# A change to a kernel

A Trainium2 kernel in raw Bass. Each change is traced through the code before it is run; then its result is given, and at the end why.

## The inputs

From the reference program:

~~~python
kernel_name = 'mk_vit_tower_d1_tok_img1024_r4_d0eb12'
~~~

The reference program's inputs, by name, type and shape:

~~~text
x: float32 [8, 3, 256, 256]
L0_tok_scharr: float32 [2, 1, 3, 3]
L0_attn_Wq: float32 [256, 256]
L0_attn_bq: float32 [256]
L0_attn_Wk: float32 [256, 256]
L0_attn_bk: float32 [256]
L0_attn_Wv: float32 [256, 256]
L0_attn_bv: float32 [256]
L0_attn_Wp: float32 [16, 16]
L0_ffn_ln_gamma: float32 [256]
L0_ffn_ln_beta: float32 [256]
L0_ffn_fc1_q: int32 [256, 1024]
L0_ffn_fc1_scales: float32 [2, 1024]
L0_ffn_fc1_bias: float32 [1024]
L0_ffn_fc2_q: int32 [1024, 256]
L0_ffn_fc2_scales: float32 [8, 256]
L0_ffn_fc2_bias: float32 [256]
~~~

## The kernel

This version passes the check below. Parts that the changes do not touch are left out, as marked.

~~~python
import concourse.bass as bass
from concourse import mybir
from contextlib import ExitStack
def vit_tower_kernel(nc, x, scharr, Wq, bq, Wk, bk, Wv, bv, Wp, ln_gamma, ln_beta,
                     fc1_q, fc1_scales, fc1_bias, fc2_q, fc2_scales, fc2_bias, out):
    fp32 = mybir.dt.float32
    fp32r = mybir.dt.float32r
    i32 = mybir.dt.int32
    ALU = mybir.AluOpType
    ACT = mybir.ActivationFunctionType
    AX = mybir.AxisListType
    P = 128
    B, C, N, E = x.shape
    NT = N // P
    KE = E // P
    D = Wp.shape[0]
    HEADS = E // D
# ... lines 18 to 20 left out
    PAIRS = B // 2
    COLS = 2 * N
    EPS = 1e-5
    GRAY = (0.2989, 0.587, 0.114)
    Q_SCALE = float(D) ** -0.5
    SPLIT = 3 * D
    HALF = P // 2
    HROWS = 27
    NCOL = HALF + SPLIT
    UNITS = HEADS // 2
# ... lines 31 to 36 stand in the diff
    PBUF = 11
    OBUF = 6
    KB = 1024
    base = (nc.sbuf_base + 63) // 64 * 64
    def at(name, kb, shape, dt):
        size = 4
        for n in shape[1:]:
            size *= n
        assert base + int(kb * KB) + size <= nc.sbuf_usable_end, name
        return nc.alloc_sbuf_tensor_at(name, shape, dt, offset=base + int(kb * KB))
    hid = at("hid", 0, [P, PAIRS, NT, 2, E], fp32)
    ident = at("ident", 16, [P, P], fp32)
# ... lines 49 to 91 left out
    halo_b = at("halo_b", 97.25, [HROWS, NT, 2, P], fp32r)
# ... lines 93 to 99 left out
    wqk_h = at("wqk_h", 127.25, [P, KE, 3 * E], fp32r)
    wqk_l = at("wqk_l", 133.25, [P, KE, 3 * E], fp32r)
    bv2 = at("bv2", 139.25, [P, NT, E], fp32)
# ... lines 103 to 113 stand in the diff
    absd = at("absd", 163, [P, NT, COLS], fp32)
    band = at("band", 167, [P, 3, 2, HALF], fp32)
    wv_src = at("wv_src", 170, [P, KE, E], fp32)
# ... lines 117 to 136 left out
    qk_dram = nc.dram_tensor("qk_parts", [PAIRS, 2, 2, E, COLS], fp32).ap()
# ... lines 138 to 143 left out
    with ctx:
        def sem(name):
            return ctx.enter_context(nc.semaphore(name))
        bank = [ctx.enter_context(nc.psum_tensor(f"bank{r}", [P, COLS], fp32)) for r in range(8)]
        p2 = bank[3:7]
        av = bank[7]
# ... lines 150 to 156 stand in the diff
        s_x = [sem(f"x_loaded{r}") for r in range(XBUF)]
        s_wraw = sem("ffn_weights_loaded")
        s_small = sem("small_loaded")
        s_masks = sem("masks_ready")
        s_ident = sem("identity_ready")
# ... lines 162 to 164 left out
        s_border = sem("gray_borders_zeroed")
        s_pick = sem("pick_ready")
        s_band = sem("band_ready")
        s_halo_g = sem("halo_split")
        s_halo_b = sem("halo_bands_ready")
# ... lines 170 to 176 stand in the diff
        s_gray = sem("gray_summed")
        s_grayh = sem("gray_high_ready")
        s_glv = sem("gray_low_by_vector")
        s_glp = sem("gray_low_by_pool")
        s_edges = sem("edges_added")
# ... lines 182 to 189 stand in the diff
        s_ent = sem("ring_filled")
        s_done = sem("ring_freed")
        s_neg = sem("neg_rows_copied")
# ... lines 193 to 216 left out
        turns = []
        for p in range(-1, PAIRS):
            if p + 1 < PAIRS:
# ... lines 220 to 251 stand in the diff
            b, i = s // UNITS, s % UNITS
            if i in (3, 7) and b + 1 < B:
                return (b + 1, i // 4)
        def out_after(s):
            b, i = s // UNITS - 1, s % UNITS
            if b >= 0 and i in ((3, 5) if b < B - 1 else (3, 4)):
                return (b, i // 4 if b == B - 1 else (i - 3) // 2)
# ... lines 259 to 264 left out
        for key in turns:
# ... lines 266 to 283 left out
        drained = {key: n for n, key in enumerate(key for key in entries if key[0] != "neg")}
        ebank, before, held = {}, {}, {}
        wide = max(n for n, key in enumerate(entries) if key[0] == "head") + 1
        for n, key in enumerate(entries):
# ... lines 288 to 303 left out
        def wait_room(eng, *keys):
            used = sorted((before[key] for key in keys if before[key]), key=lambda key: entry[key])
            for kind in (True, False):
# ... lines 307 to 322 stand in the diff
            def load_x(b):
                if b >= XBUF:
                    eng.wait_ge(s_gray, b - XBUF + 1)
                eng.dma_start(xr[:, b % XBUF], x[b].rearrange("c (t p) w -> p c t w", p=P)).then_inc(s_x[b % XBUF], 16)
            def store_qk(p, i):
                op, m = QKV[i]
                wait_read(eng, ("qkv", p, i))
                for part, src in enumerate((qk_h, qk_l)):
                    eng.dma_start(qk_dram[p, op, part, m * P:(m + 1) * P, :], src[:, i, :].bitcast(fp32)).then_inc(s_store[i], 16)
            def load_qk(p, m, k):
                r = p % 2
                op, slot, v = k // 6, k // 2 % 3, k % 2
                part = ((0, 1, 0), (0, 0, 1))[op][slot]
                dst = (qs, ks)[op]
                first = HALF * v + slot
                src = qk_dram[p, op, part, m * P:(m + 1) * P, :].rearrange("(u v d) t -> v d u t", v=2, d=D)[v]
                eng.dma_start(dst[first:first + SPLIT - 2:3, r, m * 4:(m + 1) * 4, :].bitcast(fp32), src).then_inc(s_load[r][m], 16)
# ... lines 340 to 342 left out
            def load_ffn(layer, part):
                q, sc, tiles = ((fc1_q, fc1_scales, KE), (fc2_q, fc2_scales, FT))[layer]
                lo, hi = (part % 2) * tiles // 2, (part % 2 + 1) * tiles // 2
                n = KE * F // tiles
                if part < 2:
                    src = q.rearrange("(k p) n -> p k n", p=P)[:, lo:hi]
                    eng.dma_start(wraw[:, lo * n:hi * n].rearrange("p (k n) -> p k n", k=hi - lo), src).then_inc(s_wraw, 16)
                else:
                    src = sc[lo:hi].rearrange("(a g) n -> a (g n)", a=1).broadcast_to([P, (hi - lo) * n])
# ... lines 352 to 369 stand in the diff
            for dst, src in ((gamma, ln_gamma), (beta, ln_beta), (b1col, fc1_bias)):
                eng.dma_start(dst[:], src.rearrange("(m p) -> p m", p=P), allow_slow_non_contiguous=True).then_inc(s_small, 16)
# ... lines 372 to 381 stand in the diff
                    load_qk(0, m, k)
            for i in range(4):
# ... lines 384 to 390 stand in the diff
            for i in range(4):
                store_qk(2, i)
            stored(1, 1)
# ... lines 394 to 397 left out
            wait_filled(eng, ("qkv", PAIRS - 1, 0))
# ... lines 399 to 402 left out
            for s in range(SLOTS):
                for p in (2, 3):
                    first = UNITS * (2 * p - 3) + 4
# ... lines 406 to 427 left out
        def _(eng):
            chain = [0]
            def link(ins):
# ... lines 431 to 436 stand in the diff
            for r in range(3):
                for q in (0, HALF):
                    half = masks[q:q + HALF, r]
                    eng.affine_select(out=half, in_=half, compare_op=ALU.not_equal, fill=1.0,
                                      base=1 - r, pattern=[[-1, HALF]], channel_multiplier=1).then_inc(s_masks, 1)
            eng.wait_ge(s_masks, 6)
            eng.affine_select(out=ident[:], in_=ident[:], compare_op=ALU.not_equal, fill=1.0,
                              base=0, pattern=[[-1, P]], channel_multiplier=1).then_inc(s_ident, 1)
# ... lines 445 to 449 left out
            for part in range(3):
                eng.affine_select(out=halo_m[:], in_=halo_m[:], compare_op=ALU.not_equal, fill=1.0,
                                  base=-9 * part, pattern=[[-3, 3], [-1, 3]], channel_multiplier=1).then_inc(s_halom, 1)
                eng.wait_ge(s_halom, 4 + part)
            link(eng.memset(mhalf[:], -0.5))
# ... lines 455 to 469 stand in the diff
                                   base=0, pattern=[[-D, HPT], [0, D]], channel_multiplier=1))
            eng.affine_select(out=diag, in_=diag, compare_op=ALU.is_ge, fill=0.0,
                              base=D - 1, pattern=[[D, HPT], [0, D]], channel_multiplier=-1).then_inc(s_diag, 1)
            def gray_high(b):
                eng.wait_ge(s_gray, b + 1)
                eng.tensor_scalar(gray_h[:, (b // 2) % 2, :, b % 2, 1:E + 1], gray[:, b % 2], 1.0, 0.0, ALU.mult, ALU.add).then_inc(s_grayh, 1)
            def gray_low(b):
                p = b // 2
                eng.wait_ge(s_grayh, b + 1)
                if p >= 2:
                    wait_filled(eng, ("tok", p - 2, 3))
                eng.tensor_tensor(gray_l[:, p % 2, :, b % 2, 1:E + 1], gray[:, b % 2],
                                  gray_h[:, p % 2, :, b % 2, 1:E + 1].bitcast(fp32), ALU.subtract).then_inc(s_glp, 1)
            def tok_rstd(p, t):
# ... lines 484 to 488 left out
                eng.tensor_tensor(shift_a[:, js], nmean_a[:, js], rstd[:, js], ALU.mult).then_inc(s_rstd, 1)
            def split_max(b, half):
                u = 2 * b + half
                wait_drained(eng, ("head", UNITS * b + 4 * half + 3, 1))
                if u >= 1:
                    wait_entry(eng, ("neg", (u - 1) // 2, (u - 1) % 2))
                src = negmax[:, b % 2, half * 4:(half + 1) * 4].rearrange("p u v t -> p v t u")
                hi, lo = ([negsplit[:, :, HALF * v + 4 * part:HALF * v + 4 * part + 4] for v in range(2)] for part in range(2))
# ... lines 497 to 502 left out
            def add_attention(b, t):
# ... lines 504 to 506 left out
                eng.tensor_tensor(h, h, att[:, u % 2, :], ALU.add).then_inc(s_h2, 1)
# ... lines 508 to 533 left out
            def residual(p, j):
                h = hid[:, p, j // 2, j % 2, :]
                link(eng.tensor_scalar(h, h, rplus[:, p, j:j + 1], nshift[:, p, j:j + 1], ALU.mult, ALU.add))
                eng.tensor_tensor(h, h, b2[:], ALU.add).then_inc(s_res, 1)
            def w1_step(i):
# ... lines 539 to 557 left out
                else:
                    h = slice((i - 4) * F // 2, (i - 3) * F // 2)
                    eng.tensor_tensor(w1_l[:, k, h], full[:, h], w1_h[:, k, h].bitcast(fp32), ALU.subtract).then_inc(s_w1r, 1)
            def w2_step(i):
# ... lines 562 to 565 left out
                if i == 0:
                    eng.wait_ge(s_wraw, 16 * 8)
                    link(eng.tensor_scalar(full, wraw[:, cols], -128.0, 0.5, ALU.add, ALU.mult))
                elif i in (1, 2):
                    h = slice((i - 1) * F // 2, i * F // 2)
                    link(eng.tensor_tensor(full[:, h], full[:, h], wscale[:, cols][:, h], ALU.mult))
                elif i == 3:
                    link(eng.tensor_scalar(w2h, full, 1.0, 0.0, ALU.mult, ALU.add))
# ... lines 574 to 584 stand in the diff
            gray_low(5)
            tok_rstd(2, 0)
            tok_rstd(2, 1)
            gray_low(6)
            gray_low(7)
# ... lines 590 to 623 left out
        def _(eng):
            chain = [0]
            def link(ins):
                chain[0] += 1
                ins.then_inc(s_dv, 1)
# ... lines 629 to 635 stand in the diff
                    eng.memset(g[:].rearrange("p a t b e -> p (a t b) e")[:, :, c:c + 1].bitcast(fp32), 0.0).then_inc(s_border, 1)
            eng.wait_ge(s_scharr, 16)
            eng.wait_ge(s_masks, 6)
            for dy in range(3):
                for k in range(2):
                    for dx in range(3):
                        w = s_all[:, 9 * k + 3 * dy + dx:9 * k + 3 * dy + dx + 1]
                        if dy == 0:
                            ins = eng.tensor_scalar(band[:, dx, k], masks[:, dy], w, None, ALU.mult)
# ... lines 645 to 650 left out
            eng.scalar_tensor_tensor(out=flat[2], in0=flat[0], scalar=0.5, in1=flat[1].bitcast(fp32),
                                     op0=ALU.mult, op1=ALU.subtract).then_inc(s_band, 1)
            def gray_add(b):
# ... lines 654 to 656 left out
                eng.scalar_tensor_tensor(out=g, in0=xr[:, b % XBUF, 2], scalar=GRAY[2], in1=g, op0=ALU.mult, op1=ALU.add).then_inc(s_gray, 1)
            def gray_low(b):
                p = b // 2
                eng.wait_ge(s_grayh, b + 1)
                eng.tensor_tensor(gray_l[:, p % 2, :, b % 2, 1:E + 1], gray[:, b % 2],
                                  gray_h[:, p % 2, :, b % 2, 1:E + 1].bitcast(fp32), ALU.subtract).then_inc(s_glv, 1)
            def halo_bands():
# ... lines 664 to 675 left out
                link(eng.scalar_tensor_tensor(out=halo_ws[:], in0=halo_wh[:].bitcast(fp32), scalar=is_high[:, 0:1],
                                              in1=halo_wl[:], op0=ALU.mult, op1=ALU.add))
                eng.wait_ge(s_border, 3)
                for half, col in enumerate((HALF - 1, 0)):
                    for k in range(2):
                        for t in range(NT):
                            dst = halo_b[:, t, half, HALF * k + col:HALF * k + col + 1]
                            eng.tensor_copy(dst, halo_ws[:, k, half:half + 1])
                for t in range(NT):
                    for k in range(2):
                        col = HALF * k + (HALF - 1) * (1 - t)
# ... lines 687 to 694 stand in the diff
            for op in range(2):
                eng.wait_ge(s_wt, op + 1)
                eng.tensor_copy(wtr[:, op], bank[op][:, :]).then_inc(s_wtc, 1)
            gray_add(3)
            eng.wait_ge(s_ident, 1)
            link(eng.tensor_reduce(picked[:], ident[:].rearrange("p (v c r u) -> p u v c r", v=2, c=8, r=2)[:, :, :, 0], AX.XY, ALU.add))
            eng.tensor_copy(pick[:], picked[:]).then_inc(s_pick, 1)
            def weights(op):
# ... lines 703 to 707 left out
                eng.scalar_tensor_tensor(out=wqk_l[:, :, cols], in0=folded, scalar=scale, in1=wqk_h[:, :, cols].bitcast(fp32),
                                         op0=ALU.mult, op1=ALU.subtract).then_inc(s_wready, 1)
                eng.wait_ge(s_fold, 3)
                eng.tensor_scalar(qk_bias[:, op], bank[0][:, KE * op:KE * (op + 1)], scale, None, ALU.mult).then_inc(s_wready, 1)
            def edges(p, t):
                wait_read(eng, ("tok", p, 2 * t))
                wait_read(eng, ("tok", p, 2 * t + 1))
                h = hid[:, p, t].rearrange("p b e -> p (b e)")
                eng.tensor_tensor(h, h, absd[:, t], ALU.add).then_inc(s_edges, 1)
# ... lines 717 to 723 left out
            def tok_moments(p, t):
                eng.wait_ge(s_edges, NT * p + t + 1)
                moments(hid[:, p], stats, mv, s_mv, (2 * t, 2 * t + 1))
            def xt_low(p, kf):
# ... lines 728 to 730 left out
                eng.tensor_tensor(l[:, kf], turn_bank(key)[:, :], h[:, kf].bitcast(fp32), ALU.subtract).then_inc(freed(key), 1)
            def qkv_out(p, i):
                key = ("qkv", p, i)
                if QKV[i] is None:
                    b = 2 * p + i - 4
                    wait_filled(eng, key)
                    for t in range(NT):
                        dst = vals[:, b, t, 0:HEADS * VW].rearrange("p (h v) -> p h v", v=VW)[:, :, 0:D]
                        src = turn_bank(key)[:, t * E:(t + 1) * E].rearrange("p (h d) -> p h d", d=D)
# ... lines 740 to 742 left out
                    ins.then_inc(freed(key), 1)
                else:
                    op, m = QKV[i]
                    eng.wait_ge(s_hi, 6 * p + 2 + i + 1)
                    eng.scalar_tensor_tensor(out=qk_l[:, i], in0=turn_bank(key)[:, :], scalar=qk_bias[:, op, m:m + 1],
                                             in1=qk_h[:, i].bitcast(fp32), op0=ALU.add, op1=ALU.subtract).then_inc(freed(key), 1)
            def largest(k):
                b, u = k // UNITS, k % UNITS
                if b >= 2 and u % 4 == 0:
                    eng.wait_ge(s_split, 2 * (b - 2) + u // 4 + 1)
                for v in range(2):
                    key = ("head", k, v)
                    wait_entry(eng, key)
                    eng.tensor_reduce(negmax[:, b % 2, u, v], entry_bank(key)[:, :].rearrange("p (t k) -> p t k", t=NT),
                                      AX.X, ALU.max, negate=True).then_inc(s_done, 1)
# ... lines 758 to 767 left out
            def copy_av(G):
                eng.wait_ge(s_av, G + 1)
                eng.tensor_copy(otr_of(G), av[:, 0:N]).then_inc(s_ot, 1)
# ... lines 771 to 783 left out
            def nt_parts(p, kf):
# ... lines 785 to 795 left out
                eng.tensor_scalar(ntf[:, kf], entry_bank(key)[:, :], gamma[:, kf:kf + 1], beta[:, kf:kf + 1], ALU.mult, ALU.add).then_inc(s_done, 1)
                wait_drained(eng, key)
                link(eng.tensor_copy(nt_h[:, p % 2, kf], ntf[:, kf]))
                eng.tensor_tensor(nt_l[:, p % 2, kf], ntf[:, kf], nt_h[:, p % 2, kf].bitcast(fp32), ALU.subtract).then_inc(s_nt, 1)
            def y_low(n):
                p, f = n // FT, n % FT
                eng.wait_ge(s_silu, n + 1)
                eng.tensor_tensor(y_l[:, p % 2, f], yf[:, n % 2], y_h[:, p % 2, f].bitcast(fp32), ALU.subtract).then_inc(s_y, 1)
            def add_residual(p, j):
# ... lines 805 to 809 left out
                eng.tensor_tensor(osb[:, h, b * E:(b + 1) * E], bank[4 + j][:, 0:E], hid[:, p, h, b, :], ALU.add).then_inc(s_osb, 1)
            edges(0, 0)
            tok_moments(0, 0)
            edges(0, 1)
# ... lines 814 to 822 stand in the diff
                    edges(p + 1, 0)
                if more:
                    if p == 0:
                        tok_moments(1, 0)
                        edges(1, 1)
                        tok_moments(1, 1)
                    for kf in range(KE):
                        xt_low(p, kf)
                    for i in range(2):
                        if ("tok", p + 1, i) in HEAD_AT:
                            largest(HEAD_AT["tok", p + 1, i])
                    if p:
# ... lines 835 to 852 stand in the diff
            for s in range(END):
                if s + AHEAD < SLOTS:
                    largest(s + AHEAD)
                if s in (SLOTS - 1, SLOTS + 1):
                    copy_av((s - 3) // 2)
                if out_after(s):
                    if out_after(s)[0] == B - 1:
                        y_low(out_after(s)[1])
                    scale_out(*out_after(s))
                for p, first in enumerate(LN_AT):
# ... lines 863 to 876 left out
                        add_residual(n // FT - 1, j)
            for j in range(4):
# ... lines 879 to 888 stand in the diff
                eng.wait_ge(s_x[b % XBUF], 16 * (b // XBUF + 1))
                if 2 <= b < 4:
                    eng.wait_ge(s_glv, b - 1)
                elif b >= 4:
                    eng.wait_ge(s_glp, b - 3)
                eng.activation(gray[:, b % 2], xr[:, b % XBUF, 0], ACT.Copy, scale=GRAY[0]).then_inc(s_gray0, 1)
            def gray_high(b):
                p = b // 2
                eng.wait_ge(s_gray, b + 1)
                if p >= 2:
                    wait_filled(eng, ("tok", p - 2, 3))
                eng.activation(gray_h[:, p % 2, :, b % 2, 1:E + 1], gray[:, b % 2], ACT.Copy).then_inc(s_grayh, 1)
            def edge(p, t):
                for half in range(2):
                    key = ("tok", p, 2 * t + half)
                    rows = slice(HALF * half, HALF * (half + 1))
                    wait_filled(eng, key)
                    eng.activation(hid[rows, p, t].rearrange("p b e -> p (b e)"), turn_bank(key)[0:HALF, :], ACT.Abs)
                    if p >= 1 and half == 0:
                        eng.wait_ge(s_edges, NT * (p - 1) + t + 1)
                    eng.activation(absd[rows, t], turn_bank(key)[HALF:P, :], ACT.Abs).then_inc(freed(key), 1)
            def tok_normalise(p, t):
                eng.wait_ge(s_rstd, NT * p + t + 1)
                if p >= 1 and t == 0:
                    wait_filled(eng, ("xt", p - 1, KE - 1))
# ... lines 914 to 917 left out
            def xt_high(p, kf):
                key = ("xt", p, kf)
                wait_filled(eng, key)
                if p == PAIRS - 1:
                    wait_filled(eng, ("tok", p, 3))
                elif p >= 1:
                    wait_filled(eng, ("qkv", p - 1, 5))
                eng.activation(norms_of(p)[0][:, kf], turn_bank(key)[:, :], ACT.Copy).then_inc(s_hi, 1)
            def qk_high(p, i):
# ... lines 927 to 931 left out
                eng.activation(qk_h[:, i], turn_bank(key)[:, :], ACT.Identity, bias=qk_bias[:, op, m:m + 1]).then_inc(s_hi, 1)
            def exp_head(n):
                eng.wait_ge(s_p2, n // 2 + 1)
                if n == 0:
                    eng.wait_ge(s_gray, B)
# ... lines 937 to 939 left out
            def neg_rows(b, half):
                key = ("neg", b, half)
                wait_entry(eng, key)
                if b >= 1:
                    eng.wait_ge(s_p2, UNITS * (b - 1) + 4 * (half + 1))
                eng.activation(negrow[:, half], entry_bank(key)[0:NCOL, 0:N], ACT.Copy).then_inc(s_neg, 1)
            def copy_av(G):
                eng.wait_ge(s_av, G + 1)
                if G == 0:
                    wait_read(eng, ("qkv", PAIRS - 1, 5))
                eng.activation(otr_of(G), av[:, 0:N], ACT.Copy).then_inc(s_ot, 1)
            def silu(n):
                p, f = n // FT, n % FT
                src = bank[F1_BANKS[n % 3]][:, :]
# ... lines 954 to 956 left out
                eng.activation(y_h[:, p % 2, f], src, ACT.Silu, bias=b1col[:, f:f + 1])
                if n >= 2:
                    eng.wait_ge(s_y, n - 1)
                eng.activation(yf[:, n % 2], src, ACT.Silu, bias=b1col[:, f:f + 1]).then_inc(s_silu, 1)
            gray_scale(0)
            gray_high(0)
            gray_scale(1)
# ... lines 964 to 970 stand in the diff
                edge(0, t)
            tok_normalise(0, 0)
            edge(1, 0)
            tok_normalise(0, 1)
            edge(1, 1)
            for p in range(PAIRS):
                more = p + 1 < PAIRS
                if more and p:
                    edge(p + 1, 0)
                for kf in range(KE):
# ... lines 981 to 997 stand in the diff
                        gray_high(2 * p + 5)
                if more:
# ... lines 1000 to 1013 left out
        def _(eng):
            def product(dst, pairs, more_after=False, first=True):
                steps = [(l, r) for (lh, ll), (rh, rl) in pairs for l, r in ((lh, rh), (ll, rh), (lh, rl))]
# ... lines 1017 to 1019 left out
            def tok(p, t):
                keys = [("tok", p, 2 * t + half) for half in range(2)]
                for key in keys:
                    wait_freed(eng, key)
                if t == 0:
                    if p == 0:
                        eng.wait_ge(s_glv, 2)
                    else:
                        eng.wait_ge(s_glp, 2 * p)
                dst = [turn_bank(key)[:, :].rearrange("p (b e) -> p b e", b=2) for key in keys]
                for dx in range(3):
                    for i, (w, g) in enumerate(((band_h, gray_h), (band_l, gray_h), (band_h, gray_l))):
                        for half in range(2):
                            rows = slice(HALF * half, HALF * (half + 1))
                            eng.matmul(dst[half], w[rows, dx].rearrange("p k j -> p (k j)"), g[rows, p % 2, t, :, dx:dx + E],
                                       start=dx == 0 and i == 0, stop=False)
                if p == 0:
                    return
                tok_halo(p, t)
# ... lines 1039 to 1052 stand in the diff
                if kf == 0:
                    eng.wait_ge(s_xn, NT * (p + 1))
                for b in range(2):
                    for t in range(NT):
                        c = (NT * b + t) * P
                        ins = eng.transpose(turn_bank(key)[:, c:c + P], xn[:, t, b, kf * P:(kf + 1) * P], ident[:])
                ins.then_inc(filled(key), 1)
            def qkv(p, i):
                key = ("qkv", p, i)
                xh, xl = norms_of(p)
                wait_freed(eng, key)
                if i == 0:
# ... lines 1065 to 1070 stand in the diff
                        ins = product(turn_bank(key)[:, t * E:(t + 1) * E],
                                      [((xh[:, kf, c:c + P], xl[:, kf, c:c + P]), (wqk_h[:, kf, 2 * E:], wqk_l[:, kf, 2 * E:]))
                                       for kf in range(KE)])
                else:
                    op, m = QKV[i]
                    c = op * E + m * P
                    ins = product(turn_bank(key)[:, :], [((wqk_h[:, kf, c:c + P], wqk_l[:, kf, c:c + P]), (xh[:, kf], xl[:, kf]))
                                                         for kf in range(KE)])
                ins.then_inc(filled(key), 1)
            def scores_by_query(k):
# ... lines 1081 to 1085 left out
                for t in range(NT):
                    for v in range(2):
                        rows = slice(HALF * v, HALF * v + SPLIT)
# ... lines 1089 to 1092 left out
            def scores_by_key(s):
# ... lines 1094 to 1096 left out
                if s == 0:
                    eng.wait_ge(s_pick, 1)
                    wait_drained(eng, [key for key in entries[:in_a] if ebank[key] == 3][-1])
                if u % 4 == 0:
                    wait_drained(eng, ("neg", b, u // 4))
                if s < 2:
                    for q in ((0,), (1, 2))[s]:
                        wait_read(eng, last_turns[q])
                if n >= 4:
                    eng.wait_ge(s_exp, n - 2)
                for v in range(2):
                    rows = slice(HALF * v, HALF * v + SPLIT)
                    eng.matmul(p2[(n + v) % 4][:, :].rearrange("p (t n) -> p t n", t=NT), pick[rows, u % 4:u % 4 + 1].broadcast_to([SPLIT, P]),
                               negrow[rows, u // 4].unsqueeze(1).broadcast_to([SPLIT, NT, N]), start=True, stop=False)
                for t in range(NT):
                    for v in range(2):
                        rows = slice(HALF * v, HALF * v + SPLIT)
# ... lines 1114 to 1116 left out
            def attend(G, t):
                b, g = G // 4, G % 4
                if t == 0:
# ... lines 1120 to 1122 left out
                    if G == 0:
                        eng.wait_ge(s_zero, 4)
                        wait_read(eng, last_turns[3])
                        for i in (4, 5):
                            wait_read(eng, ("qkv", PAIRS - 1, i))
# ... lines 1128 to 1135 left out
            def neg(b, half):
                key = ("neg", b, half)
                wait_room(eng, key)
                eng.wait_ge(s_split, 2 * b + half + 1)
# ... lines 1140 to 1175 left out
            def fc2(p, f, js=range(4)):
                eng.wait_ge(s_y, FT * p + f + 1)
                if f == 0 and p == 0:
                    eng.wait_ge(s_w2r, 4)
                    eng.wait_ge(s_exp, B * HEADS)
                    eng.wait_ge(s_ot, GROUPS)
                for j in js:
                    if f == 0 and p >= 1:
                        eng.wait_ge(s_osb, 4 * (p - 1) + j + 1)
                    rows = slice(j * P, (j + 1) * P)
                    ins = product(bank[4 + j][:, 0:E], [((y_h[:, p % 2, f, rows], y_l[:, p % 2, f, rows]), (w2_h[:, f], w2_l[:, f]))],
# ... lines 1187 to 1197 stand in the diff
                    for kf in range(KE):
                        c = (m * KE + kf) * P
                        ins = eng.transpose(bank[op][:, c:c + P], wsrc[:, op, kf, m * P:(m + 1) * P], ident[:])
# ... lines 1201 to 1216 left out
            def behind(*key):
                if key in NEG_AT:
                    neg(0, NEG_AT[key])
                if key in HEAD_AT:
                    scores_by_query(HEAD_AT[key])
            for p in range(PAIRS):
                more = p + 1 < PAIRS
                if more:
                    tok(p + 1, 0)
                    behind("tok", p + 1, 1)
                    if p == 0:
# ... lines 1228 to 1241 stand in the diff
            for s in range(END):
                if s % 2 == 0 and s + AHEAD < SLOTS:
                    scores_by_query(s + AHEAD)
                if s < SLOTS:
                    scores_by_key(s)
                if s % 2 == 1 and s + AHEAD < SLOTS:
# ... lines 1248 to 1254 stand in the diff
                if neg_after(s):
                    neg(*neg_after(s))
                if out_after(s):
# ... lines 1258 to 1277 left out
def kernel(**inputs):
# ... lines 1279 to 1284 left out
    for name in _INS:
        a = _np.ascontiguousarray(inputs[name])
        arrays[f"in_{name}"] = a
        args.append(nc.dram_tensor(f"in_{name}", a.shape, _mybir.dt.from_np(a.dtype), kind="ExternalInput").ap())
    args.append(nc.dram_tensor("out_0", (8, 256, 256), _mybir.dt.float32, kind="ExternalOutput").ap())
# ... lines 1290 to 1292 left out
~~~

## The check

Each version is built for the chip and then run in the instruction-level simulator with its race detector on. The run must end, and the outputs must be finite and agree with the reference within bounds. A version can fail by a data race, a semaphore race, a deadlock, NaN or inf, wrong values, a read of memory that it has not written, or a refusal by the build. The simulator fills memory that was never written with NaN and refuses most reads of bytes that still belong to an earlier tile.

## Change 1, to the kernel above

~~~diff
--- before.py
+++ after.py
@@ -31,6 +31,7 @@
     VW = D + 1
     OROWS = 32
     SLOTS = B * UNITS
+    WARM = 18
     AHEAD = 10
     GROUPS = B * 4
     XBUF = 4
@@ -103,11 +104,11 @@
     masks = at("masks", 141.25, [P, 3, HALF], fp32)
     qs = at("qs", 143, [P, 2, UNITS, COLS], fp32r)
     ks = at("ks", 175, [P, 2, UNITS, COLS], fp32r)
-    halo_x = at("halo_x", 143, [3 * NT * B, C, E], fp32)
-    halo_g = at("halo_g", 146, [3 * NT * B, E], fp32)
-    halo_h = at("halo_h", 147, [3 * NT * B, E], fp32r)
-    halo_l = at("halo_l", 148, [3 * NT * B, E], fp32r)
-    halo = at("halo", 191, [HROWS, NT, B, E], fp32r)
+    halo_x = at("halo_x", 143, [64, C, E], fp32)
+    halo_g = at("halo_g", 146, [64, E], fp32)
+    halo_h = at("halo_h", 147, [64, E], fp32r)
+    halo_l = at("halo_l", 148, [64, E], fp32r)
+    halo = at("halo", 191, [HROWS, 2, NT, 4, E], fp32r)
     wsrc = at("wsrc", 151, [P, 2, KE, E], fp32)
     wtr = at("wtr", 155, [P, 2, KE * E], fp32)
     gray = at("gray", 159, [P, 2, NT, E], fp32)
@@ -150,7 +151,7 @@
         s_scharr = sem("scharr_loaded")
         s_cleared = sem("cleared")
         s_halo_x = sem("halo_loaded")
-        s_halo = sem("halo_stacked")
+        s_halo = [sem("halo_stacked0"), sem("halo_stacked1")]
         s_wsrc = sem("wq_wk_loaded")
         s_wld = sem("wv_loaded")
         s_wpd = sem("wp_loaded")
@@ -170,7 +171,8 @@
         s_wt = sem("w_transposed")
         s_wtc = sem("w_transpose_copied")
         s_fold = sem("w_folded")
-        s_wready = sem("qkv_weights_ready")
+        s_wready = sem("qk_weights_ready")
+        s_wvready = sem("v_weights_ready")
         s_dv = sem("vector_chain")
         s_pl = sem("pool_chain")
         s_gray0 = sem("gray_begun")
@@ -182,8 +184,8 @@
         s_mv = sem("moments_ready")
         s_rstd = sem("rstd_ready")
         s_xn = sem("xn_ready")
-        s_fill = [sem(f"filled{r}") for r in range(4)]
-        s_free = [sem(f"freed{r}") for r in range(4)]
+        s_fill = [sem(f"filled{r}") for r in range(8)]
+        s_free = [sem(f"freed{r}") for r in range(8)]
         s_hi = sem("high_part_ready")
         s_store = [sem(f"qk_stored{i}") for i in range(4)]
         s_load = [[sem(f"qk_loaded{r}{m}") for m in range(KE)] for r in range(2)]
@@ -220,32 +222,40 @@
                 turns.extend(("tok", p + 1, i) for i in range(2 if p >= 0 else 4))
             if p >= 0:
                 if p + 1 < PAIRS:
-                    steps = [[("xt", p, kf) for kf in range(KE)], [("tok", p + 1, i) for i in (2, 3)]]
-                    for step in steps if p else steps[::-1]:
-                        turns.extend(step)
+                    if p == 0:
+                        turns.extend(("tok", 1, i) for i in (2, 3))
+                    turns.extend(("xt", p, kf) for kf in range(KE))
                 for i in range(6):
                     turns.append(("qkv", p, i))
+                    if i == 0 and 1 <= p < PAIRS - 1:
+                        turns.extend(("tok", p + 1, j) for j in (2, 3))
                     if (p, i) == XT_LAST:
                         turns.extend(("xt", p + 1, kf) for kf in range(KE))
         turn = {key: n for n, key in enumerate(turns)}
-        last_turns = [[key for key in turns if turn[key] % 4 == r][-1] for r in range(4)]
+        fold_over, heads_begin = turn["qkv", 0, 0], turn["tok", PAIRS - 1, 0]
+        turn_at, nth, uses = {}, {}, [[] for r in range(8)]
+        for n, key in enumerate(turns):
+            if fold_over <= n < heads_begin:
+                r = (0, 1, 2, 3, 6, 7, 4, 5)[(n - fold_over) % 8]
+            else:
+                r = 4 + (n if n < fold_over else n - heads_begin) % 4
+            turn_at[key], nth[key] = r, len(uses[r])
+            uses[r].append(key)
+        last_turns = [uses[4 + q][-1] for q in range(4)]
         def turn_bank(key):
-            return bank[4 + turn[key] % 4]
+            return bank[turn_at[key]]
         def wait_filled(eng, key):
-            n = turn[key]
-            eng.wait_ge(s_fill[n % 4], n // 4 + 1)
+            eng.wait_ge(s_fill[turn_at[key]], nth[key] + 1)
         def wait_freed(eng, key):
-            n = turn[key]
-            if n >= 4:
-                eng.wait_ge(s_free[n % 4], n // 4)
+            if nth[key]:
+                eng.wait_ge(s_free[turn_at[key]], nth[key])
         def wait_read(eng, key):
-            n = turn[key]
-            eng.wait_ge(s_free[n % 4], n // 4 + 1)
+            eng.wait_ge(s_free[turn_at[key]], nth[key] + 1)
         def filled(key):
-            return s_fill[turn[key] % 4]
+            return s_fill[turn_at[key]]
         def freed(key):
-            return s_free[turn[key] % 4]
-        HEAD_AT = {("tok", 3, 1): 0, ("tok", 3, 3): 1, ("qkv", 2, 0): 2, ("qkv", 2, 2): 3, ("qkv", 2, 3): 4, ("qkv", 2, 5): 5,
+            return s_free[turn_at[key]]
+        HEAD_AT = {("tok", 3, 1): 0, ("qkv", 2, 0): 1, ("tok", 3, 3): 2, ("qkv", 2, 2): 3, ("qkv", 2, 3): 4, ("qkv", 2, 5): 5,
                    ("qkv", 3, 0): 6, ("qkv", 3, 1): 7, ("qkv", 3, 3): 8, ("qkv", 3, 4): 9}
         NEG_AT = {("qkv", 2, 5): 0, ("qkv", 3, 4): 1}
         def neg_after(s):
@@ -307,16 +317,25 @@
                 last = [key for key in used if (key[0] == "neg") == kind][-1:]
                 if last:
                     wait_drained(eng, last[0])
+            for r in sorted({ebank[key] for key in keys if not before[key]}):
+                wait_read(eng, uses[r][-1])
         LN_AT = (SLOTS - 32, SLOTS - 10)
         F1_BANKS = (2, 1, 3)
         N3_MADE = {FT * (p - 1) + kf: (p, kf) for p in range(1, PAIRS) for kf in range(KE)}
         N3_READ = {n + 2: key for n, key in N3_MADE.items()}
-        def stack_halo(eng, dx):
+        def load_halo(eng, g):
+            for r in range(3):
+                for t in range(NT):
+                    first = 32 * g + 4 * (NT * r + t)
+                    row = (t * P + HALF - 1, t * P + HALF, P - t)[r]
+                    eng.dma_start(halo_x[first:first + 4], x[4 * g:4 * g + 4, :, row, :]).then_inc(s_halo_x, 16)
+        def stack_halo(eng, g, dx, parts=range(3)):
             lo, hi = max(0, 1 - dx), E - max(0, dx - 1)
-            for part, src in enumerate((halo_h, halo_h, halo_l)):
+            for part in parts:
+                src = (halo_h, halo_h, halo_l)[part]
                 first = 9 * part + dx
-                eng.dma_start(halo[first:first + 7:3, :, :, lo:hi].rearrange("r t b w -> r (t b) w").bitcast(fp32),
-                              src[:, lo + dx - 1:hi + dx - 1].bitcast(fp32)).then_inc(s_halo, 16)
+                eng.dma_start(halo[first:first + 7:3, g, :, :, lo:hi].rearrange("r t b w -> r (t b) w").bitcast(fp32),
+                              src[32 * g:32 * g + 24, lo + dx - 1:hi + dx - 1].bitcast(fp32)).then_inc(s_halo[g], 16)
         block = ctx.enter_context(nc.Block())
         @block.sync
         def _(eng):
@@ -352,18 +371,19 @@
                     eng.dma_start(wscale[:, lo * n:hi * n], src).then_inc(s_wraw, 16)
             eng.dma_start(s_all[:], scharr.rearrange("k o a b -> o (k a b)").broadcast_to([P, 18])).then_inc(s_scharr, 16)
             load_x(0)
-            load_x(1)
+            load_halo(eng, 0)
+            for b in range(1, 4):
+                load_x(b)
             eng.dma_start(wsrc[:, 0], Wq.rearrange("(k p) n -> p k n", p=P)).then_inc(s_wsrc, 16)
             eng.dma_start(wsrc[:, 1], Wk.rearrange("(k p) n -> p k n", p=P)).then_inc(s_wsrc, 16)
             eng.dma_start(wp_rep[:], Wp.unsqueeze(0).broadcast_to([HPT, D, D])).then_inc(s_wpd, 16)
             for i, src in enumerate((bq, bk)):
                 eng.dma_start(qk_bcol[:, i, :], src.rearrange("(m p) -> p m", p=P), allow_slow_non_contiguous=True).then_inc(s_wpd, 16)
-            load_x(2)
             eng.wait_ge(s_border, 7)
             eng.wait_ge(s_halo_g, 1)
-            for dx in (1, 2):
-                stack_halo(eng, dx)
-            load_x(3)
+            stack_halo(eng, 0, 2)
+            stack_halo(eng, 0, 1, (2,))
+            load_halo(eng, 1)
             eng.dma_start(wv_src[:], Wv.rearrange("(k p) n -> p k n", p=P)).then_inc(s_wld, 16)
             for t in range(NT):
                 eng.dma_start(bv2[:, t, :], bv.rearrange("(a n) -> a n", a=1).broadcast_to([P, E])).then_inc(s_wld, 16)
@@ -372,10 +392,15 @@
             eng.dma_start(b2[:], fc2_bias.rearrange("(a n) -> a n", a=1).broadcast_to([P, E])).then_inc(s_small, 16)
             for b in range(4, B):
                 load_x(b)
+                if b == 5:
+                    eng.wait_ge(s_halo_g, 2)
+                    for dx in range(3):
+                        stack_halo(eng, 1, dx)
             for i in range(4):
                 store_qk(0, i)
             eng.wait_ge(s_fold, 3)
-            eng.wait_ge(s_halo, 16 * 9)
+            for g in range(2):
+                eng.wait_ge(s_halo[g], 16 * 9)
             for m in range(KE):
                 stored(0, m)
                 for k in range(12):
@@ -384,7 +409,8 @@
                 store_qk(1, i)
             eng.wait_ge(s_glp, B - 2)
             eng.wait_ge(s_edges, NT * PAIRS)
-            eng.wait_ge(s_wready, 5)
+            eng.wait_ge(s_wready, 4)
+            eng.wait_ge(s_wvready, 1)
             stored(1, 0)
             for k in range(12):
                 load_qk(1, 0, k)
@@ -431,6 +457,19 @@
                 chain[0] += 1
                 ins.then_inc(s_pl, 1)
                 eng.wait_ge(s_pl, chain[0])
+            def halo_split(g):
+                rows = slice(32 * g, 32 * g + 24)
+                eng.wait_ge(s_halo_x, 16 * 6 * (g + 1))
+                if g == 1:
+                    eng.wait_ge(s_glp, 2)
+                eng.tensor_scalar(halo_g[rows], halo_x[rows, 0], GRAY[0], 0.0, ALU.mult, ALU.add)
+                for c in (1, 2):
+                    ins = eng.tensor_scalar(halo_x[rows, c], halo_x[rows, c], GRAY[c], 0.0, ALU.mult, ALU.add)
+                link(ins)
+                for c in (1, 2):
+                    link(eng.tensor_tensor(halo_g[rows], halo_g[rows], halo_x[rows, c], ALU.add))
+                link(eng.tensor_scalar(halo_h[rows], halo_g[rows], 1.0, 0.0, ALU.mult, ALU.add))
+                eng.tensor_tensor(halo_l[rows], halo_g[rows], halo_h[rows].bitcast(fp32), ALU.subtract).then_inc(s_halo_g, 1)
             eng.memset(ident[:], 0.0).then_inc(s_zero, 1)
             eng.memset(masks[:], 0.0).then_inc(s_zero, 1)
             eng.wait_ge(s_zero, 2)
@@ -455,15 +494,7 @@
             link(eng.memset(negsplit[:], 0.0))
             eng.memset(vals[:, :, :, 0:HEADS * VW].rearrange("p b t (h v) -> p (b t) h v", v=VW)[:, :, :, D:VW], 1.0).then_inc(s_zero, 1)
             eng.memset(vals[:].rearrange("p b t n -> p (b t) n")[:, :, HEADS * VW:], 0.0).then_inc(s_zero, 1)
-            eng.wait_ge(s_halo_x, 16 * 6)
-            eng.tensor_scalar(halo_g[:], halo_x[:, 0], GRAY[0], 0.0, ALU.mult, ALU.add)
-            for c in (1, 2):
-                ins = eng.tensor_scalar(halo_x[:, c], halo_x[:, c], GRAY[c], 0.0, ALU.mult, ALU.add)
-            link(ins)
-            for c in (1, 2):
-                link(eng.tensor_tensor(halo_g[:], halo_g[:], halo_x[:, c], ALU.add))
-            link(eng.tensor_scalar(halo_h[:], halo_g[:], 1.0, 0.0, ALU.mult, ALU.add))
-            eng.tensor_tensor(halo_l[:], halo_g[:], halo_h[:].bitcast(fp32), ALU.subtract).then_inc(s_halo_g, 1)
+            halo_split(0)
             eng.wait_ge(s_wpd, 48)
             diag = wp_diag[:].rearrange("p (h e) -> p h e", e=D)
             link(eng.affine_select(out=diag, in_=wp_rep[:].unsqueeze(1).broadcast_to([P, HPT, D]), compare_op=ALU.is_ge, fill=0.0,
@@ -574,11 +605,19 @@
                 else:
                     h = slice((i - 4) * F // 2, (i - 3) * F // 2)
                     eng.tensor_tensor(w2l[:, h], full[:, h], w2h[:, h].bitcast(fp32), ALU.subtract).then_inc(s_w2r, 1)
-            for b in (2, 3):
-                gray_high(b)
-                gray_low(b)
+            gray_high(2)
+            gray_low(2)
+            gray_high(3)
+            gray_low(3)
+            eng.wait_ge(s_wld, 16 * (NT + 1))
+            link(eng.tensor_scalar(wqk_h[:, :, 2 * E:], wv_src[:], 1.0, 0.0, ALU.mult, ALU.add))
+            eng.tensor_tensor(wqk_l[:, :, 2 * E:], wv_src[:], wqk_h[:, :, 2 * E:].bitcast(fp32), ALU.subtract).then_inc(s_wvready, 1)
             tok_rstd(0, 0)
             tok_rstd(0, 1)
+            eng.wait_ge(s_wvready, 1)
+            eng.wait_ge(s_rstd, 2)
+            halo_split(1)
+            eng.wait_ge(s_halo_g, 2)
             tok_rstd(1, 0)
             tok_rstd(1, 1)
             gray_low(4)
@@ -629,7 +668,7 @@
                 eng.wait_ge(s_dv, chain[0])
             eng.memset(unused[:], 0.0).then_inc(s_cleared, 1)
             for c in (0, E - 1):
-                eng.memset(halo[:].rearrange("p t b e -> p (t b) e")[:, :, c:c + 1].bitcast(fp32), 0.0).then_inc(s_border, 1)
+                eng.memset(halo[:].rearrange("p g t b e -> p (g t b) e")[:, :, c:c + 1].bitcast(fp32), 0.0).then_inc(s_border, 1)
             eng.memset(halo_b[:].bitcast(fp32), 0.0).then_inc(s_border, 1)
             for g in (gray_h, gray_l):
                 for c in (0, E + 1):
@@ -687,8 +726,8 @@
                         ins = eng.tensor_copy(halo_b[:, t, 1 - t, col:col + 1], halo_ws[:, k, 2 + t:3 + t])
                 ins.then_inc(s_halo_b, 1)
             gray_add(0)
+            gray_low(0)
             gray_add(1)
-            gray_low(0)
             gray_low(1)
             halo_bands()
             gray_add(2)
@@ -814,9 +853,6 @@
             tok_moments(0, 1)
             for op in range(2):
                 weights(op)
-            eng.wait_ge(s_wld, 16 * (NT + 1))
-            link(eng.tensor_copy(wqk_h[:, :, 2 * E:], wv_src[:]))
-            eng.tensor_tensor(wqk_l[:, :, 2 * E:], wv_src[:], wqk_h[:, :, 2 * E:].bitcast(fp32), ALU.subtract).then_inc(s_wready, 1)
             for p in range(PAIRS):
                 more = p + 1 < PAIRS
                 if more:
@@ -835,18 +871,17 @@
                         tok_moments(p + 1, 0)
                     if p + 2 < PAIRS:
                         gray_add(2 * p + 4)
-                    if p:
-                        edges(p + 1, 1)
-                        tok_moments(p + 1, 1)
-                    for i in (2, 3):
-                        if ("tok", p + 1, i) in HEAD_AT:
-                            largest(HEAD_AT["tok", p + 1, i])
                 for i in range(6):
                     qkv_out(p, i)
                     if i == 0 and p + 2 < PAIRS:
                         gray_add(2 * p + 5)
                     if ("qkv", p, i) in HEAD_AT:
                         largest(HEAD_AT["qkv", p, i])
+                    if i == 0 and more and p:
+                        edges(p + 1, 1)
+                        tok_moments(p + 1, 1)
+                        if ("tok", p + 1, 3) in HEAD_AT:
+                            largest(HEAD_AT["tok", p + 1, 3])
                     if (p, i) == XT_LAST:
                         for kf in range(KE):
                             xt_low(p + 1, kf)
@@ -879,10 +914,6 @@
                 add_residual(PAIRS - 1, j)
         @block.scalar
         def _(eng):
-            for t in range(NT):
-                for r, row in enumerate((t * P + HALF - 1, t * P + HALF, P - t)):
-                    first = B * (NT * r + t)
-                    eng.dma_start(halo_x[first:first + B], x[:, :, row, :]).then_inc(s_halo_x, 16)
             eng.wait_ge(s_cleared, 1)
             eng.activation(unused[:], unused[:], ACT.Copy)
             def gray_scale(b):
@@ -964,7 +995,8 @@
             gray_high(1)
             eng.wait_ge(s_border, 7)
             eng.wait_ge(s_halo_g, 1)
-            stack_halo(eng, 0)
+            stack_halo(eng, 0, 0)
+            stack_halo(eng, 0, 1, (0, 1))
             gray_scale(2)
             gray_scale(3)
             for t in range(NT):
@@ -981,17 +1013,17 @@
                     xt_high(p, kf)
                 if p + 2 < PAIRS:
                     gray_scale(2 * p + 4)
-                if more and p:
-                    edge(p + 1, 1)
-                if p + 2 < PAIRS:
-                    gray_high(2 * p + 4)
-                    gray_scale(2 * p + 5)
                 if p == 0:
                     eng.wait_ge(s_wready, 5)
                 if p == PAIRS - 1:
                     neg_rows(0, 0)
                 for i in range(4):
                     qk_high(p, i)
+                    if i == 0 and more and p:
+                        edge(p + 1, 1)
+                    if i == 0 and p + 2 < PAIRS:
+                        gray_high(2 * p + 4)
+                        gray_scale(2 * p + 5)
                     if i == 1 and more:
                         tok_normalise(p + 1, 0)
                     if i == 1 and p + 2 < PAIRS:
@@ -1039,14 +1071,15 @@
             def tok_halo(p, t):
                 if p == 0 and t == 0:
                     eng.wait_ge(s_halo_b, 1)
-                    eng.wait_ge(s_halo, 16 * 9)
+                if p % 2 == 0 and t == 0:
+                    eng.wait_ge(s_halo[p // 2], 16 * 9)
                 for half in range(2):
                     key = ("tok", p, 2 * t + half)
-                    eng.matmul(turn_bank(key)[:, :].rearrange("p (b e) -> p b e", b=2), halo_b[:, t, half], halo[:, t, 2 * p:2 * p + 2],
+                    eng.matmul(turn_bank(key)[:, :].rearrange("p (b e) -> p b e", b=2), halo_b[:, t, half], halo[:, p // 2, t, 2 * (p % 2):2 * (p % 2) + 2],
                                start=False, stop=True).then_inc(filled(key), 1)
-            def keep_busy(n):
+            def keep_busy(n, dst):
                 for i in range(n):
-                    eng.transpose(bank[7][:, 0:P], ident[:], ident[:])
+                    eng.transpose(dst[:, 0:P], ident[:], ident[:])
             def xt(p, kf):
                 key = ("xt", p, kf)
                 wait_freed(eng, key)
@@ -1065,6 +1098,8 @@
                     for kf in range(KE):
                         wait_read(eng, ("xt", p, kf))
                 if QKV[i] is None:
+                    if p == 0 and i == 4:
+                        eng.wait_ge(s_wvready, 1)
                     bb = i - 4
                     for t in range(NT):
                         c = (NT * bb + t) * P
@@ -1187,11 +1222,13 @@
                                   more_after=f < FT - 1, first=f == 0)
                     if f == FT - 1:
                         ins.then_inc(s_f2, 1)
+            eng.wait_ge(s_ident, 1)
+            eng.wait_ge(s_gray, 1)
+            keep_busy(WARM, bank[0])
             eng.wait_ge(s_band, 1)
             eng.wait_ge(s_border, 7)
             for t in range(NT):
                 tok(0, t)
-            eng.wait_ge(s_ident, 1)
             eng.wait_ge(s_wsrc, 32)
             for op in range(2):
                 for m in range(KE):
@@ -1228,14 +1265,14 @@
                         tok(1, 1)
                     for kf in range(KE):
                         xt(p, kf)
-                    if p:
-                        tok(p + 1, 1)
-                        behind("tok", p + 1, 3)
                 if p == 0:
-                    eng.wait_ge(s_wready, 5)
+                    eng.wait_ge(s_wready, 4)
                 for i in range(6):
                     qkv(p, i)
                     behind("qkv", p, i)
+                    if i == 0 and more and p:
+                        tok(p + 1, 1)
+                        behind("tok", p + 1, 3)
                     if (p, i) == XT_LAST:
                         for kf in range(KE):
                             xt(p + 1, kf)
@@ -1248,7 +1285,7 @@
                     scores_by_query(s + AHEAD)
                 if s == 1:
                     wait_read(eng, last_turns[3])
-                    keep_busy(8)
+                    keep_busy(8, av)
                 if s % 2 == 1 and 0 <= s - 3 < 2 * GROUPS:
                     for t in range(NT):
                         attend((s - 3) // 2, t)
~~~

### Trace

**Step 1. Hunks in order.**
- Constants: `WARM = 18` is added.
- Buffers: `halo_x/g/h/l` take 64 partitions; `halo` becomes `[HROWS, 2, NT, 4, E]`.
- Semaphores: `s_halo` becomes two. `s_wready` is split, with a new `s_wvready`. `s_fill`/`s_free` grow to 8.
- Turns: order changes and banks come from `turn_at`, with `nth` and `uses`. `HEAD_AT` moves heads 1 and 2.
- `wait_room`: adds `wait_read` on `uses[r][-1]`.
- Helpers: `load_halo`, and `stack_halo` by group.
- Sync: halo loads, stacks and waits are reordered; the second-pair load waits on `s_wready` 4 and `s_wvready` 1.
- Pool: `halo_split(g)`; the V weight split moves here.
- Vector: border memset, `gray_low(0)` order; the V weight split is removed; `edges(p+1, 1)` moves.
- Scalar: halo loads are removed, stacks split, `edge(p+1, 1)` moved.
- Tensor: halo indexing, `keep_busy(n, dst)`, waits on `s_wvready`, `s_ident`, `s_gray`, and `s_wready` 4; `tok(p+1, 1)` moves.

**Step 2. Halo shapes and bytes.** N and E are 256, B is 8, and NT and KE are 2. The new `halo` is 2·2·4·256·4 = 16384 bytes per partition, the same as 2·8·256·4 before, so it still runs from 191 to 207 KiB. The wider partition counts leave `halo_x` at 3 KiB (143 to 146) and the other three at 1 KiB each.

`load_halo` writes row `32*g + 4*(NT*r + t)` plus four images: 0..23 for g=0 and 32..55 for g=1. `stack_halo` reads `32 * g:32 * g + 24`, ordered r, t, b. The destination `"r t b w -> r (t b) w"` is [3, 8, w] in the same order. `tok_halo` reads `halo[:, p // 2, t, 2 * (p % 2):...]`, which is images 2p and 2p+1. The orders agree.

**Step 3. Are the halo edge columns written?** dx=0 leaves column 0, and dx=2 leaves column E-1. The memset covers columns 0 and E-1 of all (g t b) rows and still makes 2 increments; `halo_b` adds 1 and the gray borders 4, so 7. Both queues wait for `s_border` 7 before group 0 is stacked. Group 1 follows on the sync queue.

**Step 4. Can the halo counts be met wrongly?** `load_halo` makes 6 DMAs, 96 in all. Group 1's loads are issued only after `wait_ge(s_halo_g, 1)`, which follows the pool's wait for 96. No group 1 increment can therefore fill group 0's count, and 192 means that all landed.

`s_halo[0]` gets 3+1 DMAs from sync and 3+2 from scalar, which is 9. `s_halo[1]` gets 9 from sync. Each wait is for 16·9, the full total.

**Step 5. Does the sync queue block something that the pool needs?** At b == 5 sync waits for `s_halo_g` 2. Pool first needs `s_wld` 48 (`wv_src` and two `bv2` loads), issued earlier. It then needs moments of pair 0, which depend on images 0 and 1 and halo group 0. `load_x(4)` and `load_x(5)` need `s_gray` 1 and 2, both early. `halo_split(1)` also waits for `s_glp` 2, posted by `gray_low(2)` and `gray_low(3)` above it. No cycle arises.

**Step 6. Overlays.** `qs` at 143 covers the halo sources in its first half. `load_qk(0, ...)` comes after both `s_halo` waits, so all stack reads are done. Its second half covers `wv_src`; the pool's two reads of it finish before `s_wvready` 1, since the first is linked and the second posts it. Sync waits for that.

**Step 7. V weights.** The tensor engine's `qkv(0, 4)` reads `wqk_h[:, kf, 2 * E:]` after `wait_ge(s_wvready, 1)`. Both operands of the pool instructions are in SBUF, so GpSimd may take them. The removed vector block took with it the wait `s_wld` 48, now on the pool, and one increment of `s_wready`. Who else counts on that increment?

**Step 8. Count `s_wready`.** The printed producers in `weights(op)` are the `wqk_l` write, `.then_inc(s_wready, 1)`, and the `qk_bias` write, `.then_inc(s_wready, 1)`. With op in (0, 1) that gives 4. Before, `wqk_l[:, :, 2 * E:]` added the fifth, and all three waiters asked for 5. That line now posts `s_wvready`.

The waiters after the change:
- sync: `eng.wait_ge(s_wready, 4)`, then `s_wvready` 1;
- tensor: `eng.wait_ge(s_wready, 4)`;
- scalar, in the p loop: `if p == 0: eng.wait_ge(s_wready, 5)`, a context line, unchanged.

Lines 703 to 707 in `weights` are left out, but the two rewritten waits and the old total of 5 fit two increments per op. No printed line posts a fifth.

**Step 9. Follow the stall.** Scalar passes `xt_high(0, 0..1)` and `gray_scale(4)`, then meets 5 with the semaphore at 4. `qk_high(0, 0)` is never issued, so `s_hi` stays at 2.

Vector's `qkv_out(0, 0)` waits for `s_hi` 6·0+2+0+1 = 3 and stops. It posts no `freed` for bank 0, so `store_qk(0, 0)` on sync waits for ever. Tensor finishes its first qkv products and then stops at a bank that is not freed. None of these can raise `s_wready`: both `weights(op)` calls lie before the vector's p loop and have already run.

**Step 10. Does anything fail before that point?** Turns 0 to 9 (eight tok, two xt) use banks 4 + n % 4, as before. `qkv(0, 0..3)` then take banks 0 to 3. Bank 0 was last read by vector for `qk_bias`, and the fourth `s_wready` increment is attached to that instruction, so tensor's wait for 4 orders it. Copies of banks 0 and 1 to `wtr` come earlier on vector.

`keep_busy(WARM, bank[0])` reads `ident` after `s_ident` 1. It writes bank 0 ahead of the weight transposes on the same engine, whose matmuls the Trainium skill's TensorE page describes as completing in program order. Nobody reads bank 0 between. Of the images, its wait for `s_gray` 1 needs only image 0.

Vector's moved `gray_low(0)` needs `s_grayh` 1, which scalar posts after `gray_add(0)`, so no cycle forms.

**Step 11. Later places.** `wait_room` takes `uses[r][-1]`, and `edge(p+1, 1)` sits behind `qk_high(p, 0)` on scalar, matching tensor's `tok(p+1, 1)` behind `qkv(p, 0)`. Those trips come after the stall and cannot be the first failure.

**Step 12. Weighing.** The halo regrouping, overlays and early bank reuse close by count. The scalar wait for 5 on a semaphore that now ends at 4 is met on every schedule in the first pair. The forecast is a deadlock. The small remaining doubt is the unprinted lines of `weights`.

Verdict before the run: it deadlocks (chance of passing: 3 in 100).

### Result

The version deadlocked.

~~~text
DeadlockException: Deadlock detected!
simulate(): machine quiescent with 50 timeline(s) still parked — deadlock:
  core 0 I-1088: parked on SemWait { wait: SyncWait { sync_type: semaphore, id: 156, ant_name: Some("high_part_ready"), wait_mode: sem_ge_imm, wait_value: Some(3), wait_reg: None }, receive_overhead_ns: 7 }
  core 0 I-1874: parked on SemWait { wait: SyncWait { sync_type: semaphore, id: 127, ant_name: Some("qk_weights_ready"), wait_mode: sem_ge_imm, wait_value: Some(5), wait_reg: None }, receive_overhead_ns: 4 }
  core 0 I-199: parked on SemWait { wait: SyncWait { sync_type: semaphore, id: 148, ant_name: Some("freed0"), wait_mode: sem_ge_imm, wait_value: Some(1), wait_reg: None }, receive_overhead_ns: 0 }
[cut]
~~~

## Trying a fix

Steps 8 and 9 found this: `qk_weights_ready` 5 is scalar's unchanged wait against four increments. `high_part_ready` 3 is vector's `qkv_out(0, 0)`, and `freed0` 1 follows from it. The repair lowers scalar's count to 4, as sync and tensor have. The message is cut.

~~~diff
--- before.py
+++ after.py
@@ -1015,5 +1015,5 @@
                     gray_scale(2 * p + 4)
                 if p == 0:
-                    eng.wait_ge(s_wready, 5)
+                    eng.wait_ge(s_wready, 4)
                 if p == PAIRS - 1:
                     neg_rows(0, 0)
~~~

`weights` posts two increments per op, so 4 is reached, and its last increment comes from the `qk_bias` write that `qk_high` needs. Scalar reads no V weights; tensor and sync keep their `s_wvready` waits. The remaining risk is a fault hidden behind the stall: the eight-bank turns, the `wait_room` additions or the moved `edge(p + 1, 1)`. Their printed orders agree, so a pass is likely. Chance of passing: 88 in 100.

The patched version passed the check.

The pass confirms that four increments are reached and that the stall hid no later fault that this check finds; the patched version was not run on a chip. The patch cures the fault: scalar now waits for the full count it needs, and the patch gives up no part of the change. Sync and tensor already wait for 4, so the code shows no other place to mend. The halo, bank and turn hunks ran only together, so none is proven alone.

## Why change 1 failed

The rule is in the code: a semaphore wait passes only when the increments on that semaphore can reach its value. Before the change, the vector block's V weight split supplied the fifth increment, which satisfied all three waits.

A chip would hang as well, since no instruction raises the semaphore to 5; not run.

The trace in hindsight. The forecast was right, by the right cause; step 8 decided it and step 9 followed it to the reported values.

Step 9 is false in "then stops at a bank that is not freed". After `qkv(0, 5)` tensor likely comes next to `tok(2, 0)`, in banks 4 and 5, freed by `xt_low(0, 0)` and `xt_low(0, 1)`. It stops at `wait_ge(s_glp, 4)`, because `gray_high(4)` stands behind scalar's stalled wait.

Step 8 inferred the four increments partly over left-out lines of `weights`. The deadlock at 5 and the patched version's pass at 4 settle that count.

To carry over. When a change moves an increment from one semaphore to a new one, recount the old one's total and check every engine's wait on it, unchanged context lines included.
